# Combining one more token block before the end of the expert tiles, with one block's load held open across the conditional fallback

A Trainium2 kernel in Tile, reviewed for correctness before it was run.

## The reference

~~~python
import numpy as np
import jax
import jax.numpy as jnp
def _softmax(x, axis=-1):
    return jax.nn.softmax(x, axis=axis)
def _gelu(x):
    return jax.nn.gelu(x, approximate=True)
def _silu(x):
    return jax.nn.silu(x)
def _sigmoid(x):
    return jax.nn.sigmoid(x)
def _layernorm(x, axis=-1, eps=1e-05):
    m = jnp.mean(x, axis=axis, keepdims=True)
    v = jnp.var(x, axis=axis, keepdims=True)
    return (x - m) / jnp.sqrt(v + eps)
def _scatter_add(tgt, idx, src, axis=0):
    return tgt.at[idx].add(src)
def _segment_sum(src, seg, n):
    return jax.ops.segment_sum(src, seg, n)
kernel_name = 'mk_sandwich_d1_jaxref_r4_72d827'
def setup_inputs(seed: int=0):
    np.random.seed(seed)
    _w = jnp.asarray
    def _L0_attn_setup():
        import jax, jax.numpy as jnp
        import numpy as np
        D_MODEL = 256
        NUM_HEADS = 16
        D_H = D_MODEL // NUM_HEADS
        BATCH, SEQ = (4, 512)
        key = jax.random.key(seed)
        kx, kq, kk, kv, ko = jax.random.split(key, 5)
        sigma = (2.0 / (D_MODEL + D_MODEL)) ** 0.5
        def trunc(k):
            return jax.random.truncated_normal(k, -3.0, 3.0, (D_MODEL, D_MODEL), dtype=jnp.float32) * sigma
        return {'x': jax.random.normal(kx, (BATCH, SEQ, D_MODEL), dtype=jnp.float32), 'Wq': trunc(kq), 'Wk': trunc(kk), 'Wv': trunc(kv), 'Wo': trunc(ko)}
    _L0_attn_in = _L0_attn_setup()
    def _L0_ffn_setup():
        import jax, jax.numpy as jnp
        import numpy as np
        ALPHA = 1.702
        LIMIT = 7.0
        TOP_K = 2
        key = jax.random.key(seed)
        ks = jax.random.split(key, 4)
        B, S, H, E, I = (2, 256, 256, 8, 512)
        return {'hidden_states': jax.random.normal(ks[0], (B, S, H), jnp.float32), 'router_weight': jax.random.normal(ks[1], (E, H), jnp.float32), 'router_bias': jnp.zeros((E,), jnp.float32), 'gate_up_proj': jax.random.normal(ks[2], (E, H, 2 * I), jnp.float32) * 0.02, 'gate_up_bias': jnp.zeros((E, 2 * I), jnp.float32), 'down_proj': jax.random.normal(ks[3], (E, I, H), jnp.float32) * 0.02, 'down_bias': jnp.zeros((E, H), jnp.float32)}
    _L0_ffn_in = _L0_ffn_setup()
    _d = {'L0_attn_x': _L0_attn_in['x'], 'L0_attn_Wq': _L0_attn_in['Wq'], 'L0_attn_Wk': _L0_attn_in['Wk'], 'L0_attn_Wv': _L0_attn_in['Wv'], 'L0_attn_Wo': _L0_attn_in['Wo'], 'L0_ffn_router_weight': _L0_ffn_in['router_weight'], 'L0_ffn_router_bias': _L0_ffn_in['router_bias'], 'L0_ffn_gate_up_proj': _L0_ffn_in['gate_up_proj'], 'L0_ffn_gate_up_bias': _L0_ffn_in['gate_up_bias'], 'L0_ffn_down_proj': _L0_ffn_in['down_proj'], 'L0_ffn_down_bias': _L0_ffn_in['down_bias']}
    _x0 = _d['L0_attn_x']
    _d['L0_attn_x'] = jax.random.normal(jax.random.fold_in(jax.random.key(seed), 1), (8, 1024, 256), dtype=_x0.dtype)
    del _x0
    return _d
def reference(L0_attn_x, L0_attn_Wq, L0_attn_Wk, L0_attn_Wv, L0_attn_Wo, L0_ffn_router_weight, L0_ffn_router_bias, L0_ffn_gate_up_proj, L0_ffn_gate_up_bias, L0_ffn_down_proj, L0_ffn_down_bias):
    def _L0_attn_ref(x, Wq, Wk, Wv, Wo):
        import jax, jax.numpy as jnp
        import numpy as np
        D_MODEL = 256
        NUM_HEADS = 16
        D_H = D_MODEL // NUM_HEADS
        BATCH, SEQ = (4, 512)
        B, S, D = x.shape
        H, Dh = (NUM_HEADS, D_H)
        q = jnp.einsum('oi,bsi->bso', Wq, x)
        k = jnp.einsum('oi,bsi->bso', Wk, x)
        v = jnp.einsum('oi,bsi->bso', Wv, x)
        q = q.reshape(B, S, H, Dh).transpose(0, 2, 1, 3)
        k = k.reshape(B, S, H, Dh).transpose(0, 2, 1, 3)
        v = v.reshape(B, S, H, Dh).transpose(0, 2, 1, 3)
        scale = 1.0 / jnp.sqrt(jnp.asarray(Dh, dtype=x.dtype))
        score = jnp.einsum('bhnd,bhmd->bhnm', q, k) * scale
        causal = jnp.tril(jnp.ones((S, S), dtype=bool))
        score = jnp.where(causal, score, -jnp.inf)
        attn = jax.nn.softmax(score, axis=-1)
        out = jnp.einsum('bhnm,bhmd->bhnd', attn, v)
        out = out.transpose(0, 2, 1, 3).reshape(B, S, D)
        return jnp.einsum('oi,bsi->bso', Wo, out)
    def _L0_ffn_ref(hidden_states, router_weight, router_bias, gate_up_proj, gate_up_bias, down_proj, down_bias):
        import jax, jax.numpy as jnp
        import numpy as np
        ALPHA = 1.702
        LIMIT = 7.0
        TOP_K = 2
        B, S, H = hidden_states.shape
        E, _, two_I = gate_up_proj.shape
        I = two_I // 2
        flat = hidden_states.reshape(B * S, H)
        logits = flat @ router_weight.T + router_bias
        scores = jax.nn.softmax(logits, axis=-1)
        topk_w, topk_idx = jax.lax.top_k(scores, TOP_K)
        gu = jnp.einsum('th,ehn->ten', flat, gate_up_proj) + gate_up_bias
        gate = jnp.minimum(gu[..., :I], LIMIT)
        up = jnp.clip(gu[..., I:], -LIMIT, LIMIT)
        glu = gate * jax.nn.sigmoid(gate * ALPHA)
        act = (up + 1.0) * glu
        down = jnp.einsum('tei,eih->teh', act, down_proj) + down_bias
        gathered = jnp.take_along_axis(down, topk_idx[:, :, None], axis=1)
        out = (gathered * topk_w[:, :, None]).sum(axis=1)
        return out.reshape(B, S, H)
    x = L0_attn_x
    x = x + _layernorm(_L0_attn_ref(_layernorm(x, axis=-1), L0_attn_Wq, L0_attn_Wk, L0_attn_Wv, L0_attn_Wo), axis=-1)
    x = x + _layernorm(_L0_ffn_ref(_layernorm(x, axis=-1), L0_ffn_router_weight, L0_ffn_router_bias, L0_ffn_gate_up_proj, L0_ffn_gate_up_bias, L0_ffn_down_proj, L0_ffn_down_bias), axis=-1)
    return x
_drawn_inputs = setup_inputs
def setup_inputs(seed=0):
    import zlib
    import numpy as np
    out = dict(_drawn_inputs(seed))
    spreads = {'L0_ffn_router_bias': (0.0, 0.486),
     'L0_ffn_gate_up_bias': (0.0, 0.1),
     'L0_ffn_down_bias': (0.0, 0.1)}
    factors = {}
    for name, (base, spread) in spreads.items():
        noise = np.random.default_rng([zlib.crc32(name.encode()), seed]).standard_normal(out[name].shape)
        drawn = base * np.exp(spread * noise) if base else spread * noise
        out[name] = jnp.asarray(drawn.astype(out[name].dtype))
    for name, factor in factors.items():
        out[name] = (out[name] * factor).astype(out[name].dtype)
    return out
~~~

## The kernel before

This version passed the check below.

Parts that the change does not touch are left out, as marked.

~~~python
import itertools
from collections import deque
from contextlib import ExitStack
import concourse.bass as bass
import concourse.tile as tile
from concourse import mybir
from concourse.bass import ds, ts
from concourse.masks import make_identity
from concourse._compat import with_exitstack
F32 = mybir.dt.float32
AF = mybir.ActivationFunctionType
ALU = mybir.AluOpType
AX = mybir.AxisListType
PSUM = bass.MemoryType.PSUM
P = 128
EPS = 1e-5
NEG = -3.0e38
ALPHA = 1.702
LIMIT = 7.0
def piece(pe=0.0, dve=0.0, act=0.0, pool=0.0, after=0):
    return (pe, dve, act, pool), after
class Job:
# ... lines 23 to 25 left out
    def _next(self, now):
        got = next(self.gen, None)
        self.done = got is None
        if not self.done:
# ... lines 30 to 33 left out
def lockstep(*gens):
    live = list(gens)
    while live:
        for g in list(live):
            if next(g, "end") == "end":
                live.remove(g)
@with_exitstack
# ... lines 41 to 55 left out
):
    nc = tc.nc
    B, S, D = x.shape
    H = 16
    DH = D // H
    HS = 32
    HG = P // HS
    NG = H // HG
    VS = DH + 1
    KT = D // P
    NB = S // P
    QC = 512
    NC = S // QC
    E = router_w.shape[0]
    FF = down.shape[1]
    FT = FF // P
    TB = 512
    NT = B * S // TB
    NTB = TB // P
    I32 = mybir.dt.int32
    TOPK = 2
    TS = 256
    TN = TS // P
    R = B * S + TS
    ROWS = E * R + TS
    FULL = B * S * TOPK // TS
    HALVES = (B * S * TOPK - E) // P + E - TN * FULL
    NTILES = FULL + HALVES
    SURE = HALVES - 2
    EARLY = 12
    AFTER = [EARLY + 2 * s for s in range(SURE)]
    FREE = 3
    SOON = NT - 2
    due_at = [max(TB * TOPK // TS * n + 5, EARLY + 4) for n in range(1, SOON + 1)]
    const = ctx.enter_context(tc.tile_pool(name="const", bufs=1))
    small = ctx.enter_context(tc.tile_pool(name="small", bufs=4))
    dram = ctx.enter_context(tc.tile_pool(name="dram", bufs=1, space=bass.MemoryType.DRAM))
    x1_dram = [
        dram.tile([P, NTB, D], F32, tag=f"x1d{t}", name=f"x1d{t}") for t in range(NT)
    ]
    XD = D + 2
    xs_dram = dram.tile([ROWS, XD], F32, name="xsd")
    yt_dram = dram.tile([B * S * TOPK + NTILES * (TS + 1), D], F32, name="ytd")
    bias_dram = dram.tile([E, P, 2 * FT + D], F32, name="biasd")
    x_t = x.rearrange("b (t n p) d -> (b t) p n d", p=P, n=NTB)
    out_t = out.rearrange("b (t n p) d -> (b t) p n d", p=P, n=NTB)
    ident = const.tile([P, P], F32, name="ident")
    make_identity(nc, ident)
    nhalf = const.tile([P, NTB], F32, name="nhalf")
    nc.gpsimd.memset(nhalf, -0.5)
    cmask = const.tile([P, QC], F32, name="cmask")
    nc.gpsimd.memset(cmask, 0.0)
    nc.gpsimd.affine_select(
        out=cmask[:, QC - P :], in_=cmask[:, QC - P :], compare_op=ALU.is_ge, fill=NEG,
        base=0, pattern=[[-1, P]], channel_multiplier=1,
    )
    lower = const.tile([P, NTB, E, E], F32, name="lower")
    nc.gpsimd.memset(lower, 1.0)
    nc.gpsimd.affine_select(
        out=lower, in_=lower, compare_op=ALU.is_gt, fill=0.0,
        base=0, pattern=[[0, NTB], [1, E], [-1, E]], channel_multiplier=0,
    )
    upper = const.tile([P, NTB, E, E], F32, name="upper")
    nc.gpsimd.memset(upper, 1.0)
    nc.gpsimd.affine_select(
        out=upper, in_=upper, compare_op=ALU.is_gt, fill=0.0,
        base=0, pattern=[[0, NTB], [-1, E], [1, E]], channel_multiplier=0,
    )
    before = const.tile([P, P], F32, name="before")
    nc.gpsimd.memset(before, 1.0)
    nc.gpsimd.affine_select(
        out=before, in_=before, compare_op=ALU.is_gt, fill=0.0,
        base=0, pattern=[[1, P]], channel_multiplier=-1,
    )
    ones = const.tile([P, P], F32, name="ones")
    nc.gpsimd.memset(ones, 1.0)
    region = const.tile([P, NTB, E], F32, name="region")
    nc.gpsimd.iota(
        region, pattern=[[0, NTB], [R, E]], base=0, channel_multiplier=0,
        allow_small_or_imprecise_dtypes=True,
    )
    zeros = const.tile([P, TN, XD], F32, name="zeros")
    nc.gpsimd.memset(zeros, 0.0)
    nc.gpsimd.iota(
        zeros[:, :, D], pattern=[[P, TN]], base=B * S * TOPK, channel_multiplier=1,
        allow_small_or_imprecise_dtypes=True,
    )
    place = const.tile([P, NTB], F32, name="place")
    nc.gpsimd.iota(
        place, pattern=[[TOPK, NTB]], base=0, channel_multiplier=TOPK * NTB,
        allow_small_or_imprecise_dtypes=True,
    )
    wT = {
        name: const.tile([P, KT, D], F32, name=f"w{name}T") for name in ("q", "k", "v", "o")
    }
    rw32 = const.tile([P, KT, HS], F32, name="rw32")
    nc.gpsimd.memset(rw32, 0.0)
    rbias = const.tile([P, NTB, E], F32, name="rbias")
    slots = const.tile([P, NT, TOPK, NTB], I32, name="slots")
    chosen_w = const.tile([P, NT, TOPK, NTB], F32, name="chosen_w")
    counts = const.tile([P, NT + 1, E], F32, name="counts")
    nc.gpsimd.memset(counts, 0.0)
    routed = []
    seg_e = const.tile([P, 1], F32, name="seg_e")
    seg_i = const.tile([P, 1], I32, name="seg_i")
    nc.gpsimd.iota(seg_i, pattern=[[0, 1]], base=0, channel_multiplier=1)
    nc.vector.tensor_scalar(seg_i, seg_i, E - 1, None, ALU.bitwise_and)
    nc.vector.tensor_copy(seg_e, seg_i)
    itile = const.tile([P, NTILES], F32, name="itile")
    def count_up(ramp):
        nc.gpsimd.iota(
            ramp, pattern=[[1, NTILES]], base=0, channel_multiplier=0,
            allow_small_or_imprecise_dtypes=True,
        )
    count_up(itile)
    nc.vector.tensor_scalar(
        itile[:, FULL:], itile[:, FULL:], 1.0 / TN, FULL * (1.0 - 1.0 / TN), ALU.mult, ALU.add
    )
    fits = const.tile([1, 1], I32, name="fits")
    xp = ctx.enter_context(tc.tile_pool(name="xload", bufs=3))
    XS = TN * XD
    IN_X = NB * D // (TN * D)
    def x_buffer(name):
        return xp.tile([P, IN_X * XS], F32, tag="x", name=name)
    def load_x(b):
        xt = x_buffer(f"x_{b}")[:, : NB * D].rearrange("p (n d) -> p n d", n=NB)
        for t in range(NB // NTB):
            nc.sync.dma_start(out=xt[:, ts(t, NTB), :], in_=x_t[b * (NB // NTB) + t])
        return xt
    xs = {0: load_x(0)}
    fixed, loose = [], []
    free = [True]
    def in_order(put, scatter=False):
        if free[0]:
            return
        for before_it in fixed if scatter else fixed + loose:
            tc.add_manual_dep(
                put.ins, before_it,
                mybir.DependencyInfo(mybir.DependencyClass.NoSync, mybir.DependencyReason.DATA),
                reason="order of the source",
            )
        if scatter:
            loose.append(put.ins.name)
        else:
            fixed[:], loose[:] = [put.ins.name], []
    def apart(put, group):
        tc.declare_no_dep(put.ins, group=group, reason="scatters to different rows")
        tc.add_to_no_dep_group(group, put.ins)
    def ahead_of(load, group):
        tc.add_to_no_dep_group(group, load.ins)
    def loaded(ap, most, engine=mybir.EngineType.SP):
# ... lines 207 to 214 left out
    def fill_tails():
        tail = small.tile([P, E], F32, tag="tail", name="tail")
        nc.vector.tensor_tensor(tail, counts[:, NT, :], region[:, 0, :], ALU.add)
        itail = small.tile([P, E], I32, tag="itail", name="itail")
# ... lines 219 to 222 left out
    LATE = 4
    tables = {
        n: const.tile([1, 2, NTILES], I32, name=f"table{n}") for n in (NT - LATE, NT)
    }
    regions = {
        n: const.tile([P, NTILES], F32, name=f"regions{n}") for n in (NT - LATE, NT)
    }
    known = set()
    taken = const.tile([P, E], F32, name="taken")
    of_e = const.tile([P, E], F32, name="of_e")
    nc.vector.tensor_scalar(of_e, region[:, 0, :], 1.0 / R, seg_e, ALU.mult, ALU.is_equal)
    def table(nr):
# ... lines 235 to 237 left out
        ni = tp.tile([P, NT + 1, E], I32, tag="ni", name=f"ni_{nr}")
        fi = tp.tile([P, E], I32, tag="fi", name=f"fi_{nr}")
# ... lines 240 to 244 left out
        else:
            spare = tp.tile([P, KT, QC], F32, tag="aT0", name=f"spare_{nr}")
# ... lines 247 to 256 left out
            nc.vector.tensor_scalar(fi, fi, 1, None, ALU.bitwise_and)
            nc.vector.tensor_copy(odd[:, NT - 1, :], fi)
            yield piece(dve=0.6)
        nc.vector.tensor_scalar(ni, counts, float(TS - 1), None, ALU.add)
        nc.vector.tensor_scalar(ni, ni, log, None, ALU.logical_shift_right)
        yield piece(dve=0.6)
        nf = tp.tile([P, NT + 1, E], F32, tag="nf", name=f"nf_{nr}")
# ... lines 264 to 271 left out
        nc.vector.tensor_tensor(
            nf, nf, most.unsqueeze(1).to_broadcast([P, NT + 1, E]), ALU.min
        )
        if not first_ones:
            yield piece(dve=0.3)
            nc.vector.tensor_tensor(
                nf, nf, taken.unsqueeze(1).to_broadcast([P, NT + 1, E]), ALU.max
            )
        new = tp.tile([P, NT, E], F32, tag="new", name=f"new_{nr}")
        nc.vector.tensor_tensor(new, nf[:, 1:, :], nf[:, :NT, :], ALU.subtract)
        if first_ones:
            nc.vector.memset(new[:, nr:, :], 0.0)
        yield piece(pe=0.6, dve=0.2, after=3 if first_ones else 5)
        ps = ps_b.tile([P, 3], F32, tag="b", name=f"segps_{nr}")
        if first_ones:
            odd = new
        for k, v in enumerate((new, odd, nf[:, :NT, :])):
            nc.tensor.matmul(
                ps[:, k : k + 1], lhsT=v.rearrange("p r e -> p (r e)"), rhs=ident[:, 0:1],
                start=True, stop=True,
            )
        seg = tp.tile([P, 3], F32, tag="seg", name=f"seg_{nr}")
        nc.vector.tensor_copy(seg, ps)
        yield piece(pe=0.3, dve=0.9, after=2)
        ps = ps_b.tile([P, 3], F32, tag="b", name=f"firstps_{nr}")
# ... lines 297 to 299 left out
        ends = tp.tile([P, 2], F32, tag="ends", name=f"ends_{nr}")
        nc.vector.tensor_scalar(
            ends[:, 0:1], ps[:, 0:1], 0.0 if first_ones else float(EARLY), None, ALU.add
        )
        nc.vector.tensor_tensor(ends[:, 1:2], ends[:, 0:1], seg[:, 0:1], ALU.add)
        if not first_ones:
            alone = spare[:, 1, 4 * NTILES : 4 * NTILES + 2]
            nc.vector.tensor_scalar(
                alone[:, 0:1], ps[:, 2:3], float(FULL - EARLY), float(2 * EARLY - FULL),
                ALU.max, ALU.add,
            )
            nc.vector.tensor_tensor(alone[:, 0:1], alone[:, 0:1], ps[:, 2:3], ALU.add)
            nc.vector.tensor_tensor(alone[:, 0:1], alone[:, 0:1], ps[:, 1:2], ALU.add)
        at = tp.tile([P, 1], F32, tag="at", name=f"at_{nr}")
        nc.vector.tensor_scalar(
            at, seg_e, float(R // TS), float(-E * R // TS), ALU.mult, ALU.add
        )
        nc.vector.tensor_tensor(at, at, seg[:, 2:3], ALU.add)
        nc.vector.tensor_tensor(at, at, ends[:, 0:1], ALU.subtract)
        yield piece(dve=1.0)
        mine = tp.tile([P, NTILES], F32, tag="mine", name=f"mine_{nr}")
        nc.vector.tensor_scalar(mine, itile, ends[:, 1:2], None, ALU.is_lt)
        nc.vector.scalar_tensor_tensor(
            mine, itile, ends[:, 0:1], mine, ALU.is_ge, ALU.mult
        )
        two = tp.tile([P, 2, NTILES], F32, tag="two", name=f"two_{nr}")
        nc.vector.scalar_tensor_tensor(two[:, 1, :], itile, at, mine, ALU.add, ALU.mult)
        if not first_ones:
            yield piece(dve=0.9)
            nc.vector.tensor_tensor(alone[:, 1:2], at, ends[:, 1:2], ALU.add)
            left = spare[:, 1, :NTILES]
            nc.vector.tensor_scalar(
# ... lines 332 to 339 left out
        ps = ps_b.tile([P, 2, NTILES], F32, tag="b", name=f"tabps_{nr}")
# ... lines 341 to 345 left out
        nc.vector.tensor_scalar(
            tables[nr][:, 1, :], ps[0:1, 1, :], float(TS), float(E * R), ALU.mult, ALU.add
        )
        nc.vector.tensor_scalar(regions[nr], ps[:, 0, :], float(R), None, ALU.mult)
        if first_ones:
            yield piece(dve=0.9)
            some = tp.tile([P, 1], F32, tag="some", name=f"some_{nr}")
            nc.vector.tensor_scalar(
                some, ends[:, 0:1], -1.0, float(EARLY), ALU.mult, ALU.add
            )
            nc.vector.tensor_scalar(some, some, 0.0, seg[:, 0:1], ALU.max, ALU.min)
            each = tp.tile([P, E], F32, tag="each", name=f"each_{nr}")
            nc.vector.tensor_scalar(each, of_e, some, None, ALU.mult)
            yield piece(pe=0.3, dve=0.2, after=1)
            ps = ps_b.tile([P, E], F32, tag="b", name=f"takenps_{nr}")
# ... lines 361 to 363 left out
        if not first_ones:
            yield piece(dve=0.9)
            met, limits = (
                spare[0:1, 1, n * NTILES : n * NTILES + SOON] for n in (2, 3)
            )
            nc.gpsimd.iota(
                limits, pattern=[[TB * TOPK // TS, SOON]], base=TB * TOPK // TS + 5,
                channel_multiplier=0, allow_small_or_imprecise_dtypes=True,
            )
            nc.vector.tensor_reduce(met, nf[0:1, 1 : SOON + 1, :], AX.X, ALU.add)
            nc.vector.scalar_tensor_tensor(
                met, limits, float(EARLY + 4), met, ALU.max, ALU.is_ge
            )
            all_met = spare[0:1, 1, 4 * NTILES + 4 : 4 * NTILES + 8]
            nc.vector.tensor_reduce(all_met[:, 0:1], met, AX.X, ALU.min)
            nc.vector.tensor_reduce(
                all_met[:, 1:2], over[0:1].rearrange("p r e -> p (r e)"), AX.X, ALU.max
            )
            yield piece(dve=0.6)
# ... lines 383 to 385 left out
            nc.vector.tensor_copy(
                all_met[:, 3:4], tables[nr][:, 1, FULL + SURE : FULL + SURE + 1]
            )
            nc.vector.tensor_scalar(
                fits, all_met[:, 3:4], float(E * R), all_met[:, 2:3], ALU.is_ge, ALU.mult
            )
    def ln_steps(src, nb):
        st = small.tile([P, NTB, 6], F32, tag="st", name="st")
        mv = small.tile([P, NTB, 2], F32, tag="mv", name="mv")
# ... lines 395 to 399 left out
        ve = small.tile([P, NTB], F32, tag="ve", name="ve")
# ... lines 401 to 404 left out
        rstd = small.tile([P, NTB], F32, tag="rstd", name="rstd")
        in_order(nc.gpsimd.tensor_tensor(rstd[:, :nb], ve[:, :nb], nhalf[:, :nb], ALU.pow))
        return mv, rstd
    def ln_stats(src, nb):
        steps = ln_steps(src, nb)
        while True:
            try:
                next(steps)
            except StopIteration as end:
                return end.value
    def ln_apply(dst, src, mv, rstd, n, engine=None):
        put = (engine or nc.vector).tensor_scalar(
            dst, src, mv[:, n, 0:1], rstd[:, n : n + 1], ALU.subtract, ALU.mult
        )
        if engine is nc.gpsimd:
            in_order(put)
    tp = ctx.enter_context(tc.tile_pool(name="tables", bufs=1))
    ap2 = ctx.enter_context(tc.tile_pool(name="attn2", bufs=2))
    ps_b = ctx.enter_context(tc.tile_pool(name="ps_b", bufs=3, space=PSUM))
    with ExitStack() as attn:
        ap0 = attn.enter_context(tc.tile_pool(name="attn0", bufs=1))
        ap1 = attn.enter_context(tc.tile_pool(name="attn1", bufs=1))
        ap3 = attn.enter_context(tc.tile_pool(name="attn3", bufs=2))
        ptp = attn.enter_context(tc.tile_pool(name="pt", bufs=3))
        ps_a = attn.enter_context(tc.tile_pool(name="ps_a", bufs=2, space=PSUM))
        ps_v = attn.enter_context(tc.tile_pool(name="ps_v", bufs=1, space=PSUM))
        NU = 3
        vps, qPs, kPs = [], [], []
        uns, xnTs = {}, {}
        for i in range(2):
            vps.append(ap1.tile([P, NB, H * VS + HS - VS], F32, name=f"vpad{i}"))
        for i in range(NU):
            qPs.append(ap1.tile([P, S], F32, name=f"qP{i}"))
            kPs.append(ap1.tile([P, S], F32, name=f"kP{i}"))
        mxs = [ap1.tile([P, HG, NB, 3], F32, name=f"mx{i}") for i in range(2)]
# ... lines 440 to 442 left out
        def turn_x(b, t, xn, kt):
            ps = ps_b.tile([P, NTB, P], F32, tag="b", name=f"xps_{b}_{t}_{kt}")
            for n in range(NTB):
                nc.tensor.transpose(ps[:, n, :], xn[:, n, ts(kt, P)], ident)
            nc.scalar.copy(xnTs[b][:, kt, ts(t, TB)], ps.rearrange("p n c -> p (n c)"))
        def weights(name, wr, kt):
            ps = ps_b.tile([P, KT, P], F32, tag="b", name=f"wps_{name}_{kt}")
# ... lines 450 to 455 left out
        def begin():
            wr = {}
            for name, w, queue, tag in (
                ("q", wq, nc.sync, "avs"), ("k", wk, nc.sync, "avs"),
                ("v", wv, nc.scalar, "aT"), ("o", wo, nc.scalar, "aT"),
            ):
                wr[name] = ap2.tile([P, KT, D], F32, tag=tag, name=f"wr_{name}")
                queue.dma_start(out=wr[name], in_=w.rearrange("(t p) i -> p t i", p=P))
            wr["r"] = ap2.tile([E, D], F32, tag="xT", name="rwr")
            nc.scalar.dma_start(out=wr["r"], in_=router_w)
            wr["gub"] = ap2.tile([E * 2 * FT, P], F32, tag="xT", name="gubr")
# ... lines 467 to 472 left out
            xnTs[0] = ap0.tile([P, KT, S], F32, tag="xnT", name="xnT_0")
            steps = [ln_steps(xt[:, ts(t, NTB), :], NTB) for t in range(NC)]
            def all_of(gen):
                while True:
                    try:
                        next(gen)
                    except StopIteration as end:
                        return end.value
            def apply(t, mv, rstd):
                shift = small.tile([P, NTB], F32, tag="shift", name="shift")
# ... lines 483 to 486 left out
                xn = ap3.tile([P, NTB, D], F32, tag="xn", name=f"xn_0_{t}")
                for n in range(NTB):
                    of = xt[:, t * NTB + n, :]
                    if n % 2 and t == 0:
                        ln_apply(xn[:, n, :], of, mv, rstd, n)
# ... lines 492 to 497 left out
            for name in ("q", "k"):
                uns[0, 0, name] = ap0.tile(
# ... lines 500 to 528 left out
        def others(wr):
# ... lines 530 to 538 left out
            ps = ps_b.tile([P, KT, E], F32, tag="b", name="rps")
# ... lines 540 to 543 left out
            ps = ps_b.tile([P, E * 2 * FT], F32, tag="b", name="gubps")
            nc.tensor.transpose(ps, gubr, ident[: E * 2 * FT, : E * 2 * FT])
            bias = ap2.tile([P, E, 2 * FT], F32, tag="lgT", name="bias")
# ... lines 547 to 555 left out
        def prep(b):
            xt = xs[b]
            xnT = ap0.tile([P, KT, S], F32, tag="xnT", name=f"xnT_{b}")
            xnTs[b] = xnT
            for t in range(NB // NTB):
                mv, rstd = yield from ln_steps(xt[:, ts(t, NTB), :], NTB)
                xn = ap3.tile([P, NTB, D], F32, tag="xn", name=f"xn_{b}_{t}")
# ... lines 563 to 568 left out
        def values(b):
            xnT = xnTs[b]
            for n2 in range(NB // 2):
                yield piece(pe=1.75, act=0.6, after=0 if n2 else 1)
                ps = ps_b.tile([P, 2, D], F32, tag="b", name=f"vps_{b}_{n2}")
# ... lines 574 to 585 left out
        def project_chunk(b, g2, name, c):
            ps = ps_b.tile([P, QC], F32, tag="b", name=f"pj{name}_{b}_{g2}_{c}")
# ... lines 588 to 593 left out
        def project(b, g2):
            for name in ("q", "k"):
                uns[b, g2, name] = ap0.tile(
# ... lines 597 to 614 left out
        WHOLE, EDGE, TWO = range(3)
        STEPS = []
# ... lines 617 to 627 left out
        K = len(STEPS)
        def maxima_tiles(u):
# ... lines 630 to 633 left out
            def rows(c):
                yield piece(dve=0.2)
                nm = ap2.tile([P, HG, n], F32, tag="nm", name=f"nm_{u}_{c}")
                nc.vector.tensor_reduce(nm, mx[:, :, ts(c, n), :], AX.X, ALU.max, negate=True)
                yield piece(pe=0.15, act=0.3, after=1 if u else 4)
                ps = ps_b.tile([HG * n, P], F32, tag="b", name=f"nmps_{u}_{c}")
                nc.tensor.transpose(ps, nm.rearrange("p h i -> p (h i)"), ident)
                nmT = ap2.tile([HG * n, P], F32, tag="nmT", name=f"nmT_{u}_{c}")
# ... lines 642 to 656 left out
            def pair_of_heads(k, pair):
                kind, tiles, _ = STEPS[k]
                ps = ps_a.tile([P, 2, QC], F32, tag="a", name=f"sa_{u}_{k}_{pair}")
# ... lines 660 to 669 left out
                def reduce():
# ... lines 671 to 681 left out
                    else:
                        both, short = of_two(k)
                        if k not in edges:
                            edges[k] = ap2.tile(
# ... lines 686 to 722 left out
        def values_tiles(u):
# ... lines 724 to 731 left out
            def pair_of_heads(k, pair):
                if k not in state:
                    state[k] = ptp.tile([P, HG, QC], F32, tag="pT", name=f"pT_{u}_{k}")
                pT = state[k]
                if u == B * NG - 1 and pair:
                    both = ps_a.tile([P, 2, QC], F32, tag="a", name=f"sb_{u}_{k}_{pair}")
                    banks = [both[:, hh, :] for hh in range(2)]
                else:
                    banks = [
                        ps_b.tile([P, QC], F32, tag="b", name=f"sb_{u}_{k}_{2 * pair + hh}")
# ... lines 742 to 769 left out
            def weighted(k, half):
                pT = state[k]
                lo, hi = half * QC // 2, (half + 1) * QC // 2
                for c, j, off, at in parts(k):
# ... lines 774 to 776 left out
                    if c not in begun:
                        avs_of[c] = ps_v.tile([P, QC], F32, tag="v", name=f"av_{u}_{c}")
# ... lines 779 to 790 left out
                    if last:
                        avs = ap2.tile([P, QC], F32, tag="avs", name=f"avs_{u}_{c}")
# ... lines 793 to 799 left out
        def normalize(u, c, avs):
            b, g = divmod(u, NG)
            if (b, c) not in aTs:
                pool, tag = (ap2, "aT") if b % 2 else (tp, f"aT{c}")
                aTs[b, c] = pool.tile([P, KT, QC], F32, tag=tag, name=f"aT_{b}_{c}")
            yield piece(dve=0.6)
            ph = avs.rearrange("p (s r) -> p s r", r=HS)
            rec = ap2.tile([P, QC // HS], F32, tag="rec", name=f"rec_{u}_{c}")
# ... lines 808 to 813 left out
            avn = ap2.tile([P, QC], F32, tag="avs", name=f"avn_{u}_{c}")
# ... lines 815 to 823 left out
        def finish(b, c):
# ... lines 825 to 830 left out
            y = ap2.tile([P, NTB, D], F32, tag="y", name=f"y_{b}_{c}")
            for n2 in range(NTB // 2):
                yield piece(pe=1.75, act=0.6, after=0 if n2 else 2)
                ps = ps_b.tile([P, 2, D], F32, tag="b", name=f"yps_{b}_{c}_{n2}")
# ... lines 835 to 861 left out
        def normed(dst, src):
            mv, rstd = yield from ln_steps(src, NTB)
            yield piece(dve=0.2, after=2)
            shift = small.tile([P, NTB], F32, tag="shift", name="shift")
# ... lines 866 to 876 left out
        def route(t, x1, last):
            xn = ap2.tile([P, NTB, XD], F32, tag="xn2", name=f"xn2_{t}")
# ... lines 879 to 887 left out
            xT = ap2.tile([P, KT, TB], F32, tag="xT", name=f"xT_{t}")
            for kt in range(KT):
                yield piece(pe=0.5, act=0.6, after=0 if kt else 2)
                ps = ps_b.tile([P, NTB, P], F32, tag="b", name=f"x2ps_{t}_{kt}")
# ... lines 892 to 895 left out
            ps = ps_b.tile([P, P], F32, tag="b", name=f"lpsT_{t}")
# ... lines 897 to 902 left out
            lgT = ap2.tile([P, P], F32, tag="lgT", name=f"lgT_{t}")
            nc.scalar.copy(lgT, ps)
            yield piece(pe=0.2, dve=0.2, after=1 + more)
            lps = ps_b.tile([P, NTB, HS], F32, tag="b", name=f"lps_{t}")
            nc.tensor.transpose(lps.rearrange("p n r -> p (n r)"), lgT, ident)
            lg = ap2.tile([P, NTB, E], F32, tag="lg", name=f"lg_{t}")
            nc.vector.tensor_tensor(lg, lps[:, :, :E], rbias, ALU.add)
            yield piece(dve=0.4)
            mx = small.tile([P, NTB], F32, tag="lmx", name="lmx")
# ... lines 912 to 916 left out
            sc = ap2.tile([P, NTB, E], F32, tag="sc", name=f"sc_{t}")
# ... lines 918 to 921 left out
            sm = small.tile([P, NTB], F32, tag="lsm", name="lsm")
# ... lines 923 to 928 left out
            rank = ap2.tile([P, NTB, E], F32, tag="rank", name=f"rank_{t}")
            s_j = sc.unsqueeze(2).to_broadcast([P, NTB, E, E])
            s_e = sc.unsqueeze(3).to_broadcast([P, NTB, E, E])
            gt = ap2.tile([P, NTB, E, E], F32, tag="gt", name=f"gt_{t}")
            ge = ap2.tile([P, NTB, E, E], F32, tag="ge", name=f"ge_{t}")
# ... lines 934 to 942 left out
            is_r = ap2.tile([P, TOPK, NTB, E], F32, tag="is_r", name=f"is_r_{t}")
            chosen = ap2.tile([P, NTB, E], F32, tag="chosen", name=f"chosen_{t}")
# ... lines 945 to 948 left out
            cps = ps_b.tile([P, 2, NTB, E], F32, tag="b", name=f"cps_{t}")
# ... lines 950 to 954 left out
            counted = ap2.tile([P, 2, NTB, E], F32, tag="counted", name=f"counted_{t}")
            nc.vector.tensor_copy(counted, cps)
            yield piece(dve=1.5)
            slot = ap2.tile([P, NTB, E], F32, tag="slot", name=f"slot_{t}")
# ... lines 959 to 962 left out
            for n in range(NTB):
                nc.vector.tensor_tensor(slot[:, n, :], slot[:, n, :], so_far, ALU.add)
                after = counts[:, nth + 1, :]
                if n + 1 < NTB:
                    after = small.tile([P, E], F32, tag="after", name="after")
                nc.vector.tensor_tensor(after, so_far, counted[:, 1, n, :], ALU.add)
                so_far = after
            for of, dst in ((slot, slots), (sc, chosen_w)):
                yield piece(dve=0.6)
                pick = ap2.tile([P, TOPK, NTB, E], F32, tag="pick", name=f"pick_{t}")
# ... lines 973 to 975 left out
                if dst is slots:
                    sf = ap2.tile([P, TOPK, NTB], F32, tag="sf", name=f"sf_{t}")
# ... lines 978 to 985 left out
            first_of = ap2.tile([P, NTB, E], F32, tag="rank", name=f"first_{t}")
# ... lines 987 to 1062 left out
        DELAY = 2
# ... lines 1064 to 1162 left out
    def pool(name, bufs, **where):
        return ctx.enter_context(
            tc.tile_pool(name=name, bufs=bufs, reuse_waits="tile", **where)
# ... lines 1166 to 1172 left out
    def load_tile(i):
        tab = tables[NT - LATE if i < EARLY else NT]
        e = loaded(tab[:, 0, i : i + 1], E - 1)
        xs_sb = early.pop(i, None)
        if xs_sb is None:
            at = loaded(tab[:, 1, i : i + 1], E * R)
            xs_sb = m4.tile([P, TN, XD], F32, tag="xs", name=f"xs_{i}")
            n = blocks(i)
            load = nc.sync.dma_start(out=xs_sb[:, :n, :], in_=slot_rows(at, n))
            if i < EARLY:
                ahead_of(load, "xs")
        wg = m3.tile([P, KT, 2 * FF], F32, tag="wg", name=f"wg_{i}")
        nc.sync.dma_start(
            out=wg, in_=gate_up[ds(e, 1), :, :].rearrange("o (t p) f -> p (o t) f", p=P)
        )
        bs = m4.tile([P, 2 * FT + D], F32, tag="bs", name=f"bs_{i}")
        nc.sync.dma_start(
            out=bs, in_=bias_dram[ds(e, 1), :, :].rearrange("o p c -> p (o c)")
        )
        wd = m4.tile([P, FT, D], F32, tag="wd", name=f"wd_{i}")
        nc.sync.dma_start(
            out=wd, in_=down[ds(e, 1), :, :].rearrange("o (t p) d -> p (o t) d", p=P)
        )
        return xs_sb, wg, bs, wd
    places = m1.tile([P, NTILES, TN], I32, name="places")
    def turned(i, xs_sb):
        ps = ps_x.tile([P, KT, TS], F32, tag="x", name=f"xtps_{i}")
# ... lines 1200 to 1203 left out
        xT = m2.tile([P, KT, TS], F32, tag="xsT", name=f"xsT_{i}")[:, :, : nb * P]
        nc.scalar.copy(xT, ps[:, :, : nb * P])
        far = m4.tile([P, TN], F32, tag="far", name=f"far_{i}")[:, :nb]
        xs_sb = xs_sb[:, :nb, :]
        nc.vector.tensor_scalar(
            far, xs_sb[:, :, D], float(B * S * TOPK), float(i * (TS + 1)), ALU.is_ge, ALU.mult
        )
        nc.vector.scalar_tensor_tensor(
            far, xs_sb[:, :, D + 1], regions[NT - LATE if i < EARLY else NT][:, i : i + 1], far,
            ALU.not_equal, ALU.add,
        )
        nc.vector.tensor_tensor(places[:, i, :nb], far, xs_sb[:, :, D], ALU.add)
        return xT
    def quarter(i, f, xT, wg, bs, act):
        w = blocks(i) * P
        ps = ps_gu.tile([P, 2, TS], F32, tag="gu", name=f"gu_{i}_{f}")
        for half in range(2):
            for kt in range(KT):
# ... lines 1222 to 1226 left out
                )
            if half == 0 and i + AHEAD < EARLY:
                pump(0.6, 0.0, 0.6, 0.35)
        gt = m3.tile([P, TS], F32, tag="gate", name=f"gate_{i}_{f}")[:, :w]
        nc.vector.tensor_scalar(gt, ps[:, 0, :w], bs[:, f : f + 1], LIMIT, ALU.add, ALU.min)
        sg = m3.tile([P, TS], F32, tag="sig", name=f"sig_{i}_{f}")[:, :w]
        nc.scalar.activation(sg, gt, AF.Sigmoid, scale=ALPHA)
        up = m3.tile([P, TS], F32, tag="up", name=f"up_{i}_{f}")[:, :w]
        nc.vector.tensor_scalar(
            up, ps[:, 1, :w], bs[:, FT + f : FT + f + 1], LIMIT + 1.0, ALU.add, ALU.min
        )
        in_order(nc.gpsimd.tensor_tensor(sg, sg, gt, ALU.mult))
        if i + AHEAD < EARLY:
            pump(0.6, 0.0, 0.6, 0.35)
        def product():
            nc.vector.scalar_tensor_tensor(
                act[:, f, :w], up, 1.0 - LIMIT, sg, ALU.max, ALU.mult
            )
        return product
    def lower_half(i, act, wd, bs, final=False):
        nb = blocks(i)
        y = m4.tile([P, TN, D], F32, tag="ys", name=f"ys_{i}")
        if final:
            pss = [
                ps_gu.tile([P, 1, D], F32, tag="gu", name=f"dn_{i}_{n}") for n in range(TN)
            ]
        else:
            ps = ps_b.tile([P, TN, D], F32, tag="b", name=f"dn_{i}")
            pss = [ps[:, n : n + 1, :] for n in range(TN)]
        for n in range(nb):
            for f in range(FT):
                nc.tensor.matmul(
                    pss[n][:, 0, :], lhsT=act[:, f, ts(n, P)], rhs=wd[:, f, :],
                    start=(f == 0), stop=(f == FT - 1),
                )
            if final:
                nc.vector.tensor_tensor(y[:, n, :], pss[n][:, 0, :], bs[:, 2 * FT :], ALU.add)
            yield
        if not final:
            nc.vector.tensor_tensor(
                y[:, :nb], ps[:, :nb],
                bs[:, 2 * FT :].unsqueeze(1).to_broadcast([P, nb, D]), ALU.add,
            )
        for n in range(nb):
# ... lines 1271 to 1275 left out
            in_order(put, scatter=True)
            apart(put, "yt")
        yield
    def both(t, final=False):
        x1 = ap2.tile([P, NTB, D], F32, tag="y", name=f"x1_{t}")
        nc.sync.dma_start(out=x1, in_=x1_dram[t])
        yy = x_buffer(f"yy_{t}")[:, : NTB * TOPK * D].rearrange(
            "p (n r d) -> p n r d", n=NTB, r=TOPK
        )
        of = yt_dram[ds(t * TB * TOPK, TB * TOPK), :].rearrange(
            "(p n r) d -> p n r d", p=P, n=NTB
        )
        if final:
            for n in range(NTB):
                nc.sync.dma_start(out=yy[:, n], in_=of[:, n])
        else:
            ahead_of(nc.sync.dma_start(out=yy, in_=of), "yt")
        yield
        acc = ap2.tile([P, NTB, D], F32, tag="xT", name=f"acc_{t}")
        st = small.tile([P, NTB, 6], F32, tag="st", name="st")
        mv = small.tile([P, NTB, 2], F32, tag="mv", name="mv")
        ve = small.tile([P, NTB], F32, tag="ve", name="ve")
        rstd = small.tile([P, NTB], F32, tag="rstd", name="rstd")
        shift = small.tile([P, NTB], F32, tag="shift", name="shift")
        size = NTB // 2 if final else NTB
        for n in range(NTB + 1):
            if n < NTB:
                nc.scalar.activation(
                    acc[:, n, :], yy[:, n, 0, :], AF.Copy, scale=chosen_w[:, t, 0, n : n + 1]
                )
            if n:
                m = n - 1
                nc.vector.scalar_tensor_tensor(
                    acc[:, m, :], yy[:, m, 1, :], chosen_w[:, t, 1, m : m + 1], acc[:, m, :],
                    ALU.mult, ALU.add,
                )
# ... lines 1312 to 1322 left out
        o = ap2.tile([P, NTB, D], F32, tag="aT", name=f"o_{t}")
        for g in (slice(a, a + size) for a in range(0, NTB, size)):
# ... lines 1325 to 1329 left out
            for n in range(g.start, g.stop + 1):
# ... lines 1331 to 1339 left out
                yield
            nc.sync.dma_start(out=out_t[t][:, g], in_=o[:, g])
    def tile_alone(i):
        xs_sb, wg, bs, wd = load_tile(i)
        xT = turned(i, xs_sb)
        act = m2.tile([P, FT, TS], F32, tag="act", name=f"act_{i}")
        last = None
        for f in range(FT):
            now = quarter(i, f, xT, wg, bs, act)
            if last:
# ... lines 1350 to 1352 left out
        for _ in lower_half(i, act, wd, bs):
            pass
    AHEAD = 2
    engines = mybir.EngineType
    with tc.manual_schedule(engines={engines.PE, engines.DVE, engines.Activation}):
        free[0] = False
        loads = {0: load_tile(0)}
        for i in range(IN_X, 2 * IN_X):
            at = loaded(tables[NT - LATE][:, 1, i : i + 1], E * R)
            early[i] = m4.tile([P, TN, XD], F32, tag="xs", name=f"xs_{i}")
            ahead_of(nc.sync.dma_start(out=early[i], in_=slot_rows(at)), "xs")
        for i in range(1, AHEAD):
            loads[i] = load_tile(i)
        xTs = {0: turned(0, loads[0][0])}
        behind, left = None, None
        waiting = deque()
        ready = 0
        ends = deque()
        def an_end(i):
            if ends and i >= ends[0][0] and next(ends[0][1], "end") == "end":
                ends.popleft()
        order = []
        for i in range(FULL):
            order.append(i)
            if i in AFTER:
                order.append(FULL + AFTER.index(i))
        full = -1
        for nth, i in enumerate(order):
            full += i < FULL
            if nth + AHEAD == EARLY:
                finish_all()
            if nth + AHEAD < len(order):
                loads[order[nth + AHEAD]] = load_tile(order[nth + AHEAD])
            _, wg, bs, wd = loads.pop(i)
            xT = xTs.pop(i)
            act = m2.tile([P, FT, TS], F32, tag="act", name=f"act_{i}")
            for f in range(FT):
                now_left = quarter(i, f, xT, wg, bs, act)
                if left:
                    left()
                left = now_left
                for _ in range(0 if i >= FULL else 2 if f == FT - 1 and i % 2 else 1):
                    an_end(full)
                if f == 1 and behind:
                    next(behind)
                if f == 2:
                    if nth + 1 < len(order):
                        then = order[nth + 1]
                        xTs[then] = turned(then, loads[then][0])
                    if behind:
                        for _ in behind:
                            pass
                if i + AHEAD < EARLY:
                    pump(1.2, 1.4, 1.0, 0.7)
            while ready < SOON and full >= due_at[ready] and (
                ready < FREE or full > AFTER[-1]
            ):
                waiting.append(ready)
                ready += 1
            if waiting and len(ends) < 2:
                work = both(routed[waiting.popleft()])
                next(work)
                ends.append((full + 2, work))
            behind = lower_half(i, act, wd, bs, i == order[-1])
        left()
        for _ in behind:
            pass
        while ends or waiting:
            if not ends:
                ends.append((0, both(routed[waiting.popleft()])))
            an_end(NTILES)
        all_fits = nc.values_load(
            fits, min_val=0, max_val=1,
            skip_runtime_bounds_check_because="made on the chip from comparisons",
        )
        with tc.If(all_fits < 1):
            for i in range(FULL + SURE, NTILES):
                tile_alone(i)
            for r in range(SOON):
                for _ in both(routed[r]):
                    pass
        for r in [*waiting, *range(ready, NT)]:
            ends.append((0, both(routed[r], r == NT - 1)))
        while ends:
            an_end(NTILES)
        free[0] = True
_INS = [
# ... lines 1440 to 1443 left out
_OUTS = [((8, 1024, 256), "float32")]
def kernel(**inputs):
# ... lines 1446 to 1449 left out
    from concourse.bass_utils import run_bass_kernel_spmd as _run
    nc = _bacc.Bacc("TRN2", target_bir_lowering=False, num_devices=1)
    arrays, args = {}, []
    for name in _INS:
        a = _np.ascontiguousarray(inputs[name])
        arrays[f"in_{name}_dram"] = a
        args.append(
            nc.dram_tensor(
# ... lines 1458 to 1460 left out
    for i, (shape, dtype) in enumerate(_OUTS):
        dt = _mybir.dt.from_np(_np.dtype(dtype))
        args.append(nc.dram_tensor(f"out_{i}_dram", shape, dt, kind="ExternalOutput").ap())
# ... lines 1464 to 1469 left out
~~~

## The change

The change lets 15 of the 16 token blocks, rather than 14, start their combine step while expert tiles are still running, with the last due point capped at `FULL - 1`. The on-chip `fits` test gets the same cap, so host schedule and device check agree. The newest block is loaded before the conditional but worked on after it. If the fallback runs, that block's gathered rows are reloaded instead of the whole block being redone, and the last two full tiles give more steps to pending combine work.

~~~diff
--- before.py
+++ after.py
@@ -84,10 +84,11 @@
     SURE = HALVES - 2
     EARLY = 12
     AFTER = [EARLY + 2 * s for s in range(SURE)]
     FREE = 3
-    SOON = NT - 2
-    due_at = [max(TB * TOPK // TS * n + 5, EARLY + 4) for n in range(1, SOON + 1)]
+    SOON = NT - 1
+    EACH = TB * TOPK // TS
+    due_at = [min(max(EACH * (n + 1) + 5, EARLY + 4), FULL - 1) for n in range(SOON)]
     const = ctx.enter_context(tc.tile_pool(name="const", bufs=1))
     small = ctx.enter_context(tc.tile_pool(name="small", bufs=4))
     dram = ctx.enter_context(tc.tile_pool(name="dram", bufs=1, space=bass.MemoryType.DRAM))
     x1_dram = [
@@ -366,15 +367,16 @@
             met, limits = (
                 spare[0:1, 1, n * NTILES : n * NTILES + SOON] for n in (2, 3)
             )
             nc.gpsimd.iota(
-                limits, pattern=[[TB * TOPK // TS, SOON]], base=TB * TOPK // TS + 5,
+                limits, pattern=[[EACH, SOON]], base=EACH + 5,
                 channel_multiplier=0, allow_small_or_imprecise_dtypes=True,
             )
             nc.vector.tensor_reduce(met, nf[0:1, 1 : SOON + 1, :], AX.X, ALU.add)
-            nc.vector.scalar_tensor_tensor(
-                met, limits, float(EARLY + 4), met, ALU.max, ALU.is_ge
-            )
+            nc.vector.tensor_scalar(
+                limits, limits, float(EARLY + 4), float(FULL - 1), ALU.max, ALU.min
+            )
+            nc.vector.tensor_tensor(met, limits, met, ALU.is_ge)
             all_met = spare[0:1, 1, 4 * NTILES + 4 : 4 * NTILES + 8]
             nc.vector.tensor_reduce(all_met[:, 0:1], met, AX.X, ALU.min)
             nc.vector.tensor_reduce(
                 all_met[:, 1:2], over[0:1].rearrange("p r e -> p (r e)"), AX.X, ALU.max
@@ -1275,9 +1277,11 @@
             )
             in_order(put, scatter=True)
             apart(put, "yt")
         yield
-    def both(t, final=False):
+    again = {}
+    def both(r, final=False):
+        t = routed[r]
         x1 = ap2.tile([P, NTB, D], F32, tag="y", name=f"x1_{t}")
         nc.sync.dma_start(out=x1, in_=x1_dram[t])
         yy = x_buffer(f"yy_{t}")[:, : NTB * TOPK * D].rearrange(
             "p (n r d) -> p n r d", n=NTB, r=TOPK
@@ -1288,10 +1292,14 @@
         if final:
             for n in range(NTB):
                 nc.sync.dma_start(out=yy[:, n], in_=of[:, n])
         else:
-            ahead_of(nc.sync.dma_start(out=yy, in_=of), "yt")
+            def reload():
+                ahead_of(nc.sync.dma_start(out=yy, in_=of), "yt")
+            reload()
+            again[r] = reload
         yield
+        again.pop(r, None)
         acc = ap2.tile([P, NTB, D], F32, tag="xT", name=f"acc_{t}")
         st = small.tile([P, NTB, 6], F32, tag="st", name="st")
         mv = small.tile([P, NTB, 2], F32, tag="mv", name="mv")
         ve = small.tile([P, NTB], F32, tag="ve", name="ve")
@@ -1368,10 +1376,13 @@
         waiting = deque()
         ready = 0
         ends = deque()
         def an_end(i):
-            if ends and i >= ends[0][0] and next(ends[0][1], "end") == "end":
-                ends.popleft()
+            if ends and i >= ends[0][0]:
+                stepped.add(ends[0][1])
+                if next(ends[0][1], "end") == "end":
+                    ends.popleft()
+        stepped = set()
         order = []
         for i in range(FULL):
             order.append(i)
             if i in AFTER:
@@ -1390,9 +1401,9 @@
                 now_left = quarter(i, f, xT, wg, bs, act)
                 if left:
                     left()
                 left = now_left
-                for _ in range(0 if i >= FULL else 2 if f == FT - 1 and i % 2 else 1):
+                for _ in range(0 if i >= FULL else 2 if i >= FULL - 2 or f == FT - 1 and i % 2 else 1):
                     an_end(full)
                 if f == 1 and behind:
                     next(behind)
                 if f == 2:
@@ -1409,31 +1420,33 @@
             ):
                 waiting.append(ready)
                 ready += 1
             if waiting and len(ends) < 2:
-                work = both(routed[waiting.popleft()])
+                work = both(waiting.popleft())
                 next(work)
-                ends.append((full + 2, work))
+                ends.append((min(full + 2, max(full + 1, FULL - 2)), work))
             behind = lower_half(i, act, wd, bs, i == order[-1])
         left()
         for _ in behind:
             pass
-        while ends or waiting:
-            if not ends:
-                ends.append((0, both(routed[waiting.popleft()])))
+        while ends and ends[0][1] in stepped:
             an_end(NTILES)
+        later = {*again, *waiting}
         all_fits = nc.values_load(
             fits, min_val=0, max_val=1,
             skip_runtime_bounds_check_because="made on the chip from comparisons",
         )
         with tc.If(all_fits < 1):
             for i in range(FULL + SURE, NTILES):
                 tile_alone(i)
             for r in range(SOON):
-                for _ in both(routed[r]):
-                    pass
+                if r not in later:
+                    for _ in both(r):
+                        pass
+            for reload in again.values():
+                reload()
         for r in [*waiting, *range(ready, NT)]:
-            ends.append((0, both(routed[r], r == NT - 1)))
+            ends.append((0, both(r, r == NT - 1)))
         while ends:
             an_end(NTILES)
         free[0] = True
 _INS = [
~~~

## The check

The check is the build for the chip, then a run in the instruction-level simulator with its race detector on. The run must end, and the outputs must be finite and agree with the reference within bounds. The ways it can end:

A. it passes
B. a data race: two accesses to the same memory (SBUF, PSUM or DRAM) that nothing orders, a PSUM bank conflict among them
C. a semaphore race: a wait that different increments can meet, or an increment or clear that is not ordered with a wait and can change what the wait sees
D. deadlock or hang: instructions wait on each other for ever, whether the build finds the cycle, the simulator stops, or the run times out
E. NaN or inf turns up in an output or on the way
F. wrong values: finite, but they differ from the reference by more than the check allows
G. a read of memory that was never written or still holds another tile's data, or an access out of bounds
H. the build refuses the kernel: no space, an operand or instruction that the hardware rules do not allow, or a check of the builder such as low-precision accumulation
I. the chip stops the program with an error

## The review, before the run

Constants: NT=16, FULL=64, HALVES=7, NTILES=71, SURE=5, AFTER=[12,14,16,18,20], EACH=4, SOON=15.

**Due points against the device test.** `due_at` is 16, 16, 17, 21, …, 61, 63. The iota gives 9, 13, …, 65, and `max 16, min 63` yields the same list. At `full = d`, `behind` for tile d-1 was exhausted at `f == 2`, so tiles 0..d-1 have scattered. The test `limits >= met` asks for at most d tiles, so there is no off-by-one. For block 14, tile 63 is still to come and `met <= 63` excludes it.

**`yt_dram`.** Scatters are declared independent of the "yt" group. A load joins the group but keeps its own dependence on earlier scatters. So the load for block 14 waits for tile 62, while tile 63's scatter does not wait for that load. This is safe only if tile 63 holds no row of block 14.
- When `fits` is 1 through `met`, no full tile at slot 63 is needed by block 14.
- When fewer than 64 full tiles exist, slot 63 takes an odd half tile through `alone`, and `met`, capped by `most`, does not count it. Its tail of at most 128 rows reaches block 14 only if that expert has fewer rows in the last block, where the mean is 128. Whether `over` covers this lies in omitted lines.
- If the data give 64, `fits` becomes 0. The reload repairs the values, but the first load and tile 63's scatter would overlap unordered.

**Tail schedule.** Taking about 13 steps per block, block 12 starts at 59 and ends near 61. Block 13 loads at 61, has threshold 62 and receives 8+8 steps. Block 14 loads at 63 with threshold 64 and is not stepped in the loop. `while ends and ends[0][1] in stepped` finishes any started work and stops at block 14. Thus `again` is {14}, `waiting` is empty and `later` is {14}. The fallback redoes 0..13, reloads 14, and blocks 14 and 15 follow. No block is lost or stale.

**`again` mutation.** Each fallback `both(r)` adds and pops its own key before `again.values()` is iterated. `reload` closes over that call's own `yy` and `of`.

**Slots.** Across the conditional, block 14 holds one of two "y" slots and one of three "x" slots. `acc`, `o` and the small tiles come after the first yield, so none is held. Fallback blocks run one after another through the remaining "y" slot. With slots taken from a free pool this cannot deadlock. Two unstepped blocks would exhaust "y", but the step counts rule that out.

**`yy_14` over the branch.** It is written before, conditionally written again inside, and read after. On the untaken path the reader must still be ordered behind the first load. The old kernel already reused `o` slots before, inside and after this conditional, with DMA stores reading them, and passed. That makes correct joining likely.

**Fit test operands.** `limits` and `met` occupy columns 213–227 and 142–156 of `spare`, clear of `alone` (284–285) and `all_met` (288–291). Both start at partition 0, so they meet the Trainium skill's VectorE rule on same-quadrant inputs. Values are small integers, exact in fp32. `nf[0:1, 1:16]` is within 17 rows.

**Other checks.**
- `stepped` is bound before the first `an_end` call and keeps the generators alive, so identities cannot be reused.
- `2 if i >= FULL - 2 or f == FT - 1 and i % 2 else 1` parses as intended, and half tiles still give 0.
- No PSUM use changes.
- Block 14's `x1` needs no reload, since `x1_dram` is not rewritten.

The least trust goes to the early load of block 14: its independence from tile 63's rows, and its conditional overwrite.

A 0.68, B 0.16, C 0.02, D 0.05, E 0.01, F 0.04, G 0.02, H 0.02, I 0.00

Forecast: A

## The result

The version deadlocked.

~~~text
DeadlockException: Deadlock detected!
Tile x1_0_23411 (needed by I-23238, BassTileConditionalBlock from kernel.py::1438) is waiting for a slot of tag 'y' of pool 'attn2' (bufs=2); only 1 of that tag's slots is held (by x1_14_23207), but this control-flow block can't start until as many are free as its body uses.
If the tiles on a line above must be live at the same time, raise bufs= for their tag or give some of them another tag.
  line 1477, in kernel: with _tile.TileContext(nc) as tc:
~~~

## The repair

A later version passed the same check. Against the failing version:

~~~diff
--- before.py
+++ after.py
@@ -1273,39 +1273,44 @@
             put = nc.gpsimd.indirect_dma_start(
                 out=yt_dram[:, :],
                 out_offset=bass.IndirectOffsetOnAxis(ap=places[:, i, n : n + 1], axis=0),
                 in_=y[:, n, :], in_offset=None,
             )
             in_order(put, scatter=True)
             apart(put, "yt")
         yield
     again = {}
-    def both(r, final=False):
+    def both(r, final=False, own=None):
         t = routed[r]
-        x1 = ap2.tile([P, NTB, D], F32, tag="y", name=f"x1_{t}")
+        def like(pool, tag, name):
+            return (own or pool).tile([P, NTB, D], F32, tag=tag, name=f"{name}_{t}")
+        x1 = like(ap2, "y", "x1")
         nc.sync.dma_start(out=x1, in_=x1_dram[t])
-        yy = x_buffer(f"yy_{t}")[:, : NTB * TOPK * D].rearrange(
-            "p (n r d) -> p n r d", n=NTB, r=TOPK
-        )
+        if own:
+            yy = own.tile([P, NTB * TOPK * D], F32, tag="yy", name=f"yy_{t}")
+        else:
+            yy = x_buffer(f"yy_{t}")[:, : NTB * TOPK * D]
+        yy = yy.rearrange("p (n r d) -> p n r d", n=NTB, r=TOPK)
         of = yt_dram[ds(t * TB * TOPK, TB * TOPK), :].rearrange(
             "(p n r) d -> p n r d", p=P, n=NTB
         )
         if final:
             for n in range(NTB):
                 nc.sync.dma_start(out=yy[:, n], in_=of[:, n])
         else:
             def reload():
                 ahead_of(nc.sync.dma_start(out=yy, in_=of), "yt")
             reload()
-            again[r] = reload
+            if not own:
+                again[r] = reload
         yield
         again.pop(r, None)
-        acc = ap2.tile([P, NTB, D], F32, tag="xT", name=f"acc_{t}")
+        acc = like(ap2, "xT", "acc")
         st = small.tile([P, NTB, 6], F32, tag="st", name="st")
         mv = small.tile([P, NTB, 2], F32, tag="mv", name="mv")
         ve = small.tile([P, NTB], F32, tag="ve", name="ve")
         rstd = small.tile([P, NTB], F32, tag="rstd", name="rstd")
         shift = small.tile([P, NTB], F32, tag="shift", name="shift")
         size = NTB // 2 if final else NTB
         for n in range(NTB + 1):
             if n < NTB:
                 nc.scalar.activation(
@@ -1322,19 +1327,19 @@
             yield
             if n and n % size == 0:
                 g = slice(n - size, n)
                 nc.vector.tensor_scalar(
                     ve[:, g], mv[:, g, 1:2].rearrange("p n c -> p (n c)"), EPS, None, ALU.add
                 )
                 in_order(nc.gpsimd.tensor_tensor(rstd[:, g], ve[:, g], nhalf[:, g], ALU.pow))
         yield
         yield
-        o = ap2.tile([P, NTB, D], F32, tag="aT", name=f"o_{t}")
+        o = acc if own else like(ap2, "aT", "o")
         for g in (slice(a, a + size) for a in range(0, NTB, size)):
             nc.vector.scalar_tensor_tensor(
                 shift[:, g], mv[:, g, 0:1].rearrange("p n c -> p (n c)"), -1.0, rstd[:, g],
                 ALU.mult, ALU.mult,
             )
             yield
             for n in range(g.start, g.stop + 1):
                 if n < g.stop:
                     nc.scalar.activation(
@@ -1434,19 +1439,19 @@
         all_fits = nc.values_load(
             fits, min_val=0, max_val=1,
             skip_runtime_bounds_check_because="made on the chip from comparisons",
         )
         with tc.If(all_fits < 1):
             for i in range(FULL + SURE, NTILES):
                 tile_alone(i)
             for r in range(SOON):
                 if r not in later:
-                    for _ in both(r):
+                    for _ in both(r, own=m1):
                         pass
             for reload in again.values():
                 reload()
         for r in [*waiting, *range(ready, NT)]:
             ends.append((0, both(r, r == NT - 1)))
         while ends:
             an_end(NTILES)
         free[0] = True
 _INS = [
~~~

## Which parts matter

Each of these was run through the same check:

- only the part of the repair at lines 1282 to 1288 (from `def both(r, final=False):`) of the failing version: deadlocked, as before
- the repair without its part at lines 1299 to 1302 (from `again[r] = reload`) of the failing version: passed the check
- the repair without its part at lines 1331 to 1331 (from `o = ap2.tile([P, NTB, D], F32, tag="aT", name=f"o_{t}")`) of the failing version: passed the check
- the repair without its part at lines 1443 to 1443 (from `for _ in both(r):`) of the failing version: deadlocked, as before

## Why

**The fault.** The change keeps one combine step open across the conditional, while the conditional's body draws tiles from the same tag.

With `FULL` = 64, the last entry of `due_at` is min(max(65, 16), 63) = 63. That block becomes ready at the last full tile, where `full` is 63. Its threshold is `min(full + 2, max(full + 1, FULL - 2))` = min(65, 64) = 64. `an_end(full)` therefore never steps it inside the loop.

In code order the holder comes first. `work = both(waiting.popleft())` and `next(work)` run the generator to its first `yield`. By then it has taken `x1` with `tag="y"` from `ap2` (bufs=2) and issued the two loads. `while ends and ends[0][1] in stepped` then leaves it alone, because it was never stepped.

The waiter comes next. This is `with tc.If(all_fits < 1)`, whose body runs `for _ in both(r)` for every `r` not in `later`. Each of those calls takes another `x1` of the same tag and pool.

The rest of the held generator comes last, in `while ends: an_end(NTILES)` after the conditional. The only use of `x1` before the first `yield` is its load, so every reader stands there.

The cycle follows. The conditional is scheduled as one unit and cannot start until as many "y" slots are free as its body uses. One is held by `x1_14_23207`, and the message says the free ones are too few, so the body counts as using both. The held slot is released only after its readers, which stand behind the conditional. They cannot simply move ahead of it, because the body may also rewrite that block's `yy` through `reload()`, and `acc` is computed from `yy`. The lines that read `x1` are left out.

The version before drained everything with `while ends or waiting`, so no "y" slot was held when the conditional started.

**The repair.** The cure has two parts.
- `own=None`, `like(...)` and the choice of `yy` let a call of `both` take `x1` and `yy` from a pool given by the caller.
- `both(r, own=m1)` makes the fallback blocks use that choice.

The body then asks for no slot of `attn2` tag "y", so the held tile no longer stands in its way. This removes the cycle and does not merely silence the check. The open block stays open and is still reloaded where needed.

The runs show that the second half is needed; without the first, `both` has no `own` to accept. The part at 1282 to 1288 alone deadlocked as before, since no caller passes `own`. The repair without 1443 also deadlocked.

Two other parts can each be left out singly; leaving out both at once is not run.
- The part at 1299 to 1302 (the guard on `again[r] = reload`, and `acc` through `like`) can be left out. `again.pop(r, None)` already removes each fallback entry, and the open block takes no "xT" slot before the conditional.
- The part at 1331 (`o = acc if own`) can be left out for the same reason with tag "aT".

The new `due_at`, the comparison for `met` and the doubled steps in the last two tiles are untouched by the repair.

**Not settled.** Whether moving `x1` alone would be enough is not run. The open block also holds one of the three "x" slots of `xload`, and the old body used that tag, so the same wait could follow there. The message suggests `bufs=`; bufs=3 for "y" is not run. How the builder counts what a body uses is known only through its message.

## On a chip

Nothing shown says it would harm a chip: the deadlock is found while the kernel is built, so no program reaches one. The tool's message is a wait for tile slots and names no semaphore or engine. This rests on that message, not on a skill page.

## The review in hindsight

The review found the right place. It wrote that "Across the conditional, block 14 holds one of two "y" slots", and its trace of the tail schedule gave exactly the open block that the tool reports.

The step that went wrong is "Fallback blocks run one after another through the remaining "y" slot. With slots taken from a free pool this cannot deadlock." It assumed that the body of a conditional gets its slots tile by tile, as straight-line code does, and that blocks written one after another need only one slot. Neither was checked. A Tile `If` schedules its contents as a discrete unit that nothing outside can interleave with, so its slots must be available when it starts. Fourteen `x1` tiles on a two-slot tag can fill both slots.

The deleted lines gave the warning before any run. The old `while ends or waiting` emptied every open block before the conditional, so the earlier pass proved nothing about a tile held across it on a tag that the body also uses. The comfort that the review drew from the old kernel's `o` slots concerned the ordering of `yy_14` over the branch, not slot counts, and nothing shown contradicts it: the repaired version still reloads that block inside the body and passed the check.

The sentence "Two unstepped blocks would exhaust "y"" applied the right idea with the wrong count, since one was already too many.

## What to carry to other kernels

When a change keeps a tile alive across a conditional, list every tag that tile holds and every tag the body allocates from. A tag on both lists needs enough free slots for the whole body at the moment it starts, even if the body's work is written serially. Giving the body's copies their own pool removed the wait here. A line that drains pending work before a conditional may be what lets its body get its slots, so treat its removal as a slot change.
